# A change to a kernel

A Trainium2 kernel in raw Bass. Each change is traced through the code before it is run; then its result is given, and at the end why.

## The inputs

From the reference program:

~~~python
kernel_name = 'mk_adj_preln_d4_adj_r2_a666d0'
~~~

The reference program's inputs, by name, type and shape:

~~~text
x: float32 [4096, 128]
adj: float32 [4096, 4096]
L0_gnn_kernel: float32 [128, 128]
L0_gnn_bias: float32 [128]
L1_gnn_W1: float32 [128, 128]
L1_gnn_b1: float32 [128]
L1_gnn_W2: float32 [128, 128]
L1_gnn_b2: float32 [128]
L2_gnn_weight: float32 [3, 128, 128]
L2_gnn_bias: float32 [128]
L3_gnn_weight: float32 [128, 128]
~~~

## The kernel

This version passes the check below.

~~~python
from contextlib import ExitStack
import numpy as np
import concourse.bass as bass
from concourse import mybir
F32 = mybir.dt.float32
F32R = mybir.dt.float32r
ACT = mybir.ActivationFunctionType
ALU = mybir.AluOpType
N = 4096
P = 128
BANK = 512
SEG = 1024
SEGS = N // SEG
TILES = N // P
SUB = SEG // P
PRODUCTS = 6
EPS = 1e-5
WEIGHTS = 7
BIASES = 4
WHOLE = [15, 31]
SPLIT = [j for j in range(TILES) if j not in WHOLE]
RAW_SLOTS = 6
SPLIT_SLOTS = 5
LOADS = len(SPLIT) // RAW_SLOTS
AHEAD = 5
assert len(SPLIT) % RAW_SLOTS == 0 and len(SPLIT) % SPLIT_SLOTS == 0
assert all((j + 1) % (2 * SUB) == 0 for j in WHOLE)
SUMMED = {0: (5, 9, 13, 15, 20, 25, 28, 31), 1: (0, 3, 7, 21, 29), 2: (2, 8, 10, 14, 19, 23), 4: (4, 6, 12, 17, 22, 27, 30), 5: (1, 11, 16, 18, 24, 26)}
SUM_ENDS = (2, 5)
assert sorted(sum(SUMMED.values(), ())) == list(range(TILES))
START = -1
NORMED = (START, 0, 2, 4)
PLAIN = (1, 3)
NORM = [("center", 6), ("square", 10), ("variance", 12), ("weight", 12), ("deviation", 17), ("inverse_deviation", 17), ("scale", 19), ("scale_rest", 20), ("split_high", 21), ("split_low", 22)]
WEIGHT_ONLY = [("evacuate", 4), ("weight", 6), ("split_high", 11), ("split_low", 12)]
STEPS = {
    0: [("evacuate", 4), ("residual", 5)] + NORM,
    1: WEIGHT_ONLY,
    2: [("evacuate", 4), ("residual", 5)] + NORM
       + [("diagonal", 22), ("broadcast", 25), ("normed", 29)],
    3: WEIGHT_ONLY,
    4: [("residual", 5)] + NORM,
    5: [("copy_degree", 2), ("divide", 5)],
}
START_STEPS = {
    1: [("deviation", 4), ("inverse_deviation", 3), ("scale", 4), ("scale_rest", 4),
        ("split_high", 5), ("split_low", 5)],
    2: [("center", 1), ("square", 6), ("variance", 6), ("weight", 6), ("deviation", 10),
        ("inverse_deviation", 10), ("scale", 11), ("scale_rest", 11), ("split_high", 12),
        ("split_low", 12)],
    3: [("center", 8), ("square", 13), ("variance", 13), ("weight", 13), ("deviation", 17),
        ("inverse_deviation", 17), ("scale", 18), ("scale_rest", 19), ("split_high", 20),
        ("split_low", 20)],
}
OWN_STEPS = {
    2: [("degree", 26), ("keep_degree", 30)],
    5: [("degree", 26), ("inverse_degree", 29), ("inverse_diagonal", 30),
        ("spread_degree", 30)],
}
def steps_after(p, q, j):
    first = isinstance(q, int)
    if p == 0 and first:
        steps = [(s, START, quarter) for quarter in START_STEPS
                 for s, at in START_STEPS[quarter] if at == j]
    else:
        kind, done = (p - 1, SEGS - 1) if first else (p, q - 1)
        steps = [(s, kind, done) for s, at in STEPS[kind] if at == j]
    return steps + [(s, p, q) for s, at in OWN_STEPS.get(p, []) if at == j]
def epilogues_before(kinds, kind):
    return SEGS * sum(k in kinds for k in range(START, kind))
def build(nc, adj_tiles, x_t, weights, biases, out_t):
    ctx = ExitStack()
    with ctx:
        def sbuf(name, shape, dtype=F32):
            return ctx.enter_context(nc.sbuf_tensor(name, shape, dtype))
        def psum(name, shape):
            return ctx.enter_context(nc.psum_tensor(name, shape, F32))
        def semaphore(name):
            return ctx.enter_context(nc.semaphore(name))
        g_high = [sbuf(f"g_high{i}", [P, N], F32R) for i in range(2)]
        g_low = [sbuf(f"g_low{i}", [P, N], F32R) for i in range(2)]
        g_whole = [sbuf(f"g_whole{i}", [P, len(WHOLE) * P]) for i in range(2)]
        x = sbuf("x", [P, N])
        h2 = sbuf("h2", [P, N])
        kept = sbuf("kept", [P, len(WHOLE), N])
        raw = sbuf("raw", [P, RAW_SLOTS, SEG])
        a_high = sbuf("a_high", [P, SPLIT_SLOTS, SEG], F32R)
        a_low = sbuf("a_low", [P, SPLIT_SLOTS, SEG], F32R)
        scratch = sbuf("scratch", [P, SEG])
        h = sbuf("h", [P, SEG])
        w = sbuf("w", [P, WEIGHTS, P])
        b = sbuf("b", [P, BIASES])
        identity = sbuf("identity", [P, P])
        centering = sbuf("centering", [P, P])
        ones = sbuf("ones", [P, P])
        average = sbuf("average", [P, 1])
        eps = sbuf("eps", [P, 1])
        std = sbuf("std", [P, SUB])
        rstd = sbuf("rstd", [P, SUB])
        degrees = sbuf("degrees", [P, SEGS * SUB])
        inverse = sbuf("inverse", [P, SUB])
        acc = psum("acc", [P, 2, SEG])
        centered = psum("centered", [P, SEG])
        g_psum = psum("g_psum", [P, SEG])
        raw_loaded = [semaphore(f"raw_loaded{i}") for i in range(RAW_SLOTS)]
        kept_loaded = [semaphore(f"kept_loaded{i}") for i in range(len(WHOLE))]
        x_loaded = [semaphore(f"x_loaded{i}") for i in range(SEGS)]
        small_loaded = semaphore("small_loaded")
        zeroed = semaphore("zeroed")
        identity_made = semaphore("identity_made")
        constants_made = semaphore("constants_made")
        weights_made = semaphore("weights_made")
        high_ready = semaphore("high_ready")
        low_ready = semaphore("low_ready")
        tile_added = semaphore("tile_added")
        tile_used = semaphore("tile_used")
        evacuated = semaphore("evacuated")
        x_ready = semaphore("x_ready")
        center_done = semaphore("center_done")
        square_ready = semaphore("square_ready")
        relu_ready = semaphore("relu_ready")
        variance_done = semaphore("variance_done")
        std_ready = semaphore("std_ready")
        rstd_ready = semaphore("rstd_ready")
        weight_done = semaphore("weight_done")
        scaled = semaphore("scaled")
        g_high_ready = semaphore("g_high_ready")
        g_whole_ready = semaphore("g_whole_ready")
        g_ready = semaphore("g_ready")
        diagonal_ready = semaphore("diagonal_ready")
        broadcast_done = semaphore("broadcast_done")
        h2_ready = semaphore("h2_ready")
        h2_used = semaphore("h2_used")
        degree_done = semaphore("degree_done")
        degree_kept = semaphore("degree_kept")
        degree_summed = semaphore("degree_summed")
        inverse_ready = semaphore("inverse_ready")
        inverse_diagonal_ready = semaphore("inverse_diagonal_ready")
        spread_done = semaphore("spread_done")
        spread_ready = semaphore("spread_ready")
        divided = semaphore("divided")
        out_ready = semaphore("out_ready")
        out_stored = semaphore("out_stored")
        W0, W1, W2, K0, K1, K2, W3 = (w[:, i, :] for i in range(7))
        TWICE_K2, K0_LESS_K2 = K2, K0
        WEIGHT = {START: W0, 0: W1, 1: W2, 2: TWICE_K2, 3: identity[:], 4: W3}
        def columns(tensor, q, first=0, size=SEG):
            return tensor[:, bass.ds(q * SEG + first, size)]
        def each_sub(ap):
            return ap.rearrange("p (s f) -> p s f", s=SUB)
        def tile_count(p, q, j):
            return (p * SEGS + q) * TILES + j + 1
        def split_count(p, q, j):
            return (p * SEGS + q) * len(SPLIT) + SPLIT.index(j % TILES) + 1 - (
                len(SPLIT) if j < 0 else 0)
        def added_count(p, q, j):
            if j < 0:
                owner = p - 1 if isinstance(q, int) else p
                return added_count(p, q, 0) - (0 in SUMMED.get(p, ())) - sum(
                    i > j + TILES for i in SUMMED.get(owner, ()))
            before = SEGS * sum(len(SUMMED[i]) for i in range(p) if i in SUMMED)
            return before + q * len(SUMMED.get(p, ())) + sum(i <= j for i in SUMMED.get(p, ()))
        def raw_tile(j):
            return raw[:, SPLIT.index(j) % RAW_SLOTS, :]
        def whole_tile(q, j):
            return kept[:, WHOLE.index(j), bass.ds(q * SEG, SEG)]
        def wait_whole(engine, p, q, j):
            if p == 0:
                engine.wait_ge(kept_loaded[WHOLE.index(j)], 16 * (q + 1))
        def start_buffers(kind, q):
            if kind == START and q % 2:
                return acc[:, 1, :], h2[:, 2 * SEG:3 * SEG], h2[:, 3 * SEG:4 * SEG]
            return centered[:], scratch[:], h[:]
        def run_segments(engine, segment):
            for p in range(PRODUCTS):
                segment(p, 0)
                with engine.Fori(1, SEGS) as q:
                    segment(p, q)
        block = ctx.enter_context(nc.Block())
        @block.sync
        def _(sp):
            def segment(p, q):
                first = isinstance(q, int)
                for j in range(TILES):
                    source = adj_tiles[bass.ds(q * TILES + j, 1), :, :].rearrange("t p c -> (t p) c")
                    if j in WHOLE:
                        if p == 0:
                            sp.dma_start(whole_tile(q, j), source).then_inc(
                                kept_loaded[WHOLE.index(j)], 16)
                        continue
                    k = SPLIT.index(j)
                    if p or not first or k >= RAW_SLOTS:
                        before = SPLIT[k - RAW_SLOTS] - (TILES if k < RAW_SLOTS else 0)
                        owner = p - 1 if k < RAW_SLOTS and first else p
                        if before % TILES in SUMMED.get(owner, ()):
                            sp.wait_ge(tile_added, added_count(p, q, before))
                        else:
                            sp.wait_ge(low_ready, split_count(p, q, before))
                    sp.dma_start(raw_tile(j), source).then_inc(raw_loaded[k % RAW_SLOTS], 16)
            sp.dma_start(columns(x, 0), columns(x_t, 0)).then_inc(x_loaded[0], 16)
            run_segments(sp, segment)
        @block.gpsimd
        def _(pool):
            nc.gpsimd.memset(identity[:], 0.0).then_inc(zeroed, 1)
            pool.wait_ge(zeroed, 1)
            nc.gpsimd.affine_select(out=identity[:], in_=identity[:], compare_op=ALU.not_equal,
                                    fill=1.0, base=0, pattern=[[-1, P]],
                                    channel_multiplier=1).then_inc(identity_made, 1)
            with pool.Fori(0, SEGS) as q:
                pool.wait_ge(out_ready, q + 1)
                pool.dma_start(columns(out_t, q), columns(x, q)).then_inc(out_stored, 16)
                pool.wait_ge(out_stored, (q + 1) * 16)
        @block.scalar
        def _(act):
            act.dma_start(columns(x, 1), columns(x_t, 1)).then_inc(x_loaded[1], 16)
            act.dma_start(w[:], weights).then_inc(small_loaded, 16)
            act.dma_start(b[:], biases).then_inc(small_loaded, 16)
            for q in range(2, SEGS):
                act.dma_start(columns(x, q), columns(x_t, q)).then_inc(x_loaded[q], 16)
            act.wait_ge(constants_made, 1)
            nc.scalar.activation(std[:, 0:1], eps[:], ACT.Sqrt)
            def evacuate(kind, q):
                act.wait_ge(tile_used, tile_count(kind, q, TILES - 1))
                y = acc[:, q % 2, :]
                if kind == 3:
                    step = nc.scalar.activation(h[:], y, ACT.Copy)
                else:
                    bias = b[:, kind:kind + 1]
                    step = nc.scalar.activation(h[:] if kind == 1 else scratch[:], y, ACT.Relu, bias=bias)
                step.then_inc(evacuated, 1)
            def square(kind, q):
                e = epilogues_before(NORMED, kind) + q
                act.wait_ge(center_done, e + 1)
                source, squared, positive = start_buffers(kind, q)
                if kind == START and q == 2:
                    act.wait_ge(g_ready, q)
                nc.scalar.activation(squared, source, ACT.Square).then_inc(square_ready, 1)
                nc.scalar.activation(positive, source, ACT.Relu).then_inc(relu_ready, 1)
            def deviation(kind, q):
                e = epilogues_before(NORMED, kind) + q
                act.wait_ge(variance_done, e + 1)
                nc.scalar.activation(std[:], start_buffers(kind, q)[0][:, 0:SUB], ACT.Sqrt,
                                     bias=eps[:]).then_inc(std_ready, 1)
            def scale(kind, q, subs=range(SUB // 2)):
                act.wait_ge(weight_done, (kind + 1) * SEGS + q + 1)
                act.wait_ge(rstd_ready, epilogues_before(NORMED, kind) + q + 1)
                if kind == START and q:
                    act.wait_ge(g_ready, q)
                for s in subs:
                    nc.scalar.activation(each_sub(scratch[:])[:, s, :], each_sub(g_psum[:])[:, s, :],
                                         ACT.Copy, scale=rstd[:, s:s + 1]).then_inc(scaled, 1)
            def scale_rest(kind, q):
                scale(kind, q, range(SUB // 2, SUB))
            def split_high(kind, q):
                if kind in NORMED:
                    act.wait_ge(scaled, SUB * (epilogues_before(NORMED, kind) + q + 1))
                    source = scratch
                else:
                    act.wait_ge(weight_done, (kind + 1) * SEGS + q + 1)
                    source = g_psum
                nc.scalar.activation(g_whole[(kind + 1) % 2][:, bass.ds(q // 2 * P, P)],
                                     source[:, SEG - P:SEG], ACT.Copy).then_inc(g_whole_ready, 1)
                nc.scalar.activation(columns(g_high[(kind + 1) % 2], q), source[:],
                                     ACT.Copy).then_inc(g_high_ready, 1)
            def diagonals(out, column):
                for s in range(SUB):
                    step = nc.scalar.activation(each_sub(out)[:, s, :], identity[:], ACT.Copy,
                                                scale=column[:, s:s + 1])
                return step
            def diagonal(kind, q):
                diagonals(columns(h2, q), rstd).then_inc(diagonal_ready, 1)
            def inverse_diagonal(kind, q):
                act.wait_ge(inverse_ready, q + 1)
                diagonals(scratch[:], inverse).then_inc(inverse_diagonal_ready, 1)
            def copy_degree(kind, q):
                act.wait_ge(spread_done, q + 1)
                nc.scalar.activation(h[:], centered[:], ACT.Copy).then_inc(spread_ready, 1)
            steps = dict(evacuate=evacuate, square=square, deviation=deviation, scale=scale,
                         scale_rest=scale_rest, split_high=split_high,
                         diagonal=diagonal, inverse_diagonal=inverse_diagonal,
                         copy_degree=copy_degree)
            def split_tile(p, q, j):
                k = SPLIT.index(j)
                act.wait_ge(raw_loaded[k % RAW_SLOTS], 16 * ((p * SEGS + q) * LOADS + k // RAW_SLOTS + 1))
                if p or not isinstance(q, int) or k >= SPLIT_SLOTS:
                    before = SPLIT[k - SPLIT_SLOTS] - (TILES if k < SPLIT_SLOTS else 0)
                    act.wait_ge(tile_used, tile_count(p, q, before))
                nc.scalar.activation(a_high[:, k % SPLIT_SLOTS, :], raw_tile(j),
                                     ACT.Copy).then_inc(high_ready, 1)
            def segment(p, q):
                for j in range(TILES):
                    if j in SPLIT and (p or not isinstance(q, int) or j >= AHEAD):
                        split_tile(p, q, j)
                    for step, kind, done in steps_after(p, q, j):
                        if step in steps:
                            steps[step](kind, done)
            square(START, 0)
            for j in range(2):
                split_tile(0, 0, j)
            deviation(START, 0)
            square(START, 1)
            scale(START, 0)
            scale_rest(START, 0)
            split_high(START, 0)
            for j in range(2, AHEAD):
                split_tile(0, 0, j)
            act.wait_ge(weights_made, 2)
            run_segments(act, segment)
            copy_degree(PRODUCTS - 1, SEGS - 1)
        @block.vector
        def _(dve):
            nc.vector.memset(ones[:], 1.0)
            nc.vector.memset(average[:], 1.0 / P)
            nc.vector.memset(eps[:], EPS)
            dve.wait_ge(identity_made, 1)
            nc.vector.tensor_scalar(centering[:], identity[:], 1.0 / P, None,
                                    ALU.subtract).then_inc(constants_made, 1)
            dve.wait_ge(small_loaded, 32)
            nc.vector.tensor_tensor(K0_LESS_K2, K0, K2, ALU.subtract).then_inc(weights_made, 1)
            dve.wait_ge(weights_made, 1)
            nc.vector.tensor_scalar(TWICE_K2, K2, 2.0, None, ALU.mult).then_inc(weights_made, 1)
            def residual(kind, q):
                if kind == 4:
                    dve.wait_ge(tile_used, tile_count(kind, q, TILES - 1))
                    step = nc.vector.scalar_tensor_tensor(columns(x, q), acc[:, q % 2, :], b[:, 3:4],
                                                          columns(x, q), ALU.add, ALU.add)
                else:
                    dve.wait_ge(evacuated, kind * SEGS + q + 1)
                    step = nc.vector.tensor_tensor(columns(x, q), columns(x, q), scratch[:], ALU.add)
                step.then_inc(x_ready, 1)
            def inverse_deviation(kind, q):
                e = epilogues_before(NORMED, kind) + q
                dve.wait_ge(std_ready, e + 1)
                if kind == START and q:
                    dve.wait_ge(scaled, SUB * q)
                nc.vector.reciprocal(rstd[:], std[:]).then_inc(rstd_ready, 1)
                dve.wait_ge(rstd_ready, e + 1)
            def split_low(kind, q):
                dve.wait_ge(g_high_ready, (kind + 1) * SEGS + q + 1)
                source = scratch if kind in NORMED else g_psum
                nc.vector.tensor_tensor(columns(g_low[(kind + 1) % 2], q), source[:],
                                        columns(g_high[(kind + 1) % 2], q).bitcast(F32),
                                        ALU.subtract).then_inc(g_ready, 1)
            def normed(kind, q):
                dve.wait_ge(broadcast_done, q + 1)
                nc.vector.tensor_tensor(columns(h2, q), h[:], centered[:], ALU.mult).then_inc(h2_ready, 1)
            def keep_degree(p, q):
                dve.wait_ge(degree_done, SUM_ENDS.index(p) * SEGS + q + 1)
                mine = degrees[:, bass.ds(q * SUB, SUB)]
                if p == 2:
                    step = nc.vector.tensor_copy(mine, g_psum[:, 0:SUB])
                else:
                    dve.wait_ge(degree_kept, SEGS + q)
                    step = nc.vector.tensor_tensor(mine, mine, g_psum[:, 0:SUB], ALU.add)
                step.then_inc(degree_kept, 1)
            def inverse_degree(p, q):
                dve.wait_ge(degree_done, SUM_ENDS.index(p) * SEGS + q + 1)
                nc.vector.tensor_tensor(inverse[:], degrees[:, bass.ds(q * SUB, SUB)],
                                        centered[:, 0:SUB], ALU.add).then_inc(degree_summed, 1)
                dve.wait_ge(degree_summed, q + 1)
                nc.vector.reciprocal(inverse[:], inverse[:]).then_inc(inverse_ready, 1)
            def divide(p, q):
                dve.wait_ge(tile_used, tile_count(p, q, TILES - 1))
                dve.wait_ge(spread_ready, q + 1)
                nc.vector.tensor_tensor(scratch[:], acc[:, q % 2, :], h[:],
                                        ALU.mult).then_inc(divided, 1)
                dve.wait_ge(divided, q + 1)
                nc.vector.tensor_tensor(columns(x, q), columns(x, q), scratch[:],
                                        ALU.add).then_inc(out_ready, 1)
            def add_tile(p, q, j):
                mine = SUMMED[p]
                if j in WHOLE:
                    wait_whole(dve, p, q, j)
                tile = whole_tile(q, j) if j in WHOLE else raw_tile(j)
                sums = acc[:, 1 - q % 2, :] if p == 3 else columns(h2, q)
                if p in (0, 3, 4) and j == mine[0]:
                    if p == 3:
                        dve.wait_ge(evacuated, 3 * SEGS + q)
                    if p == 4:
                        dve.wait_ge(h2_used, q + 1)
                    step = nc.vector.tensor_copy(sums, tile)
                else:
                    dve.wait_ge(tile_added, added_count(p, q, j) - 1)
                    out = sums
                    if p in SUM_ENDS and j == mine[-1]:
                        out = scratch[:]
                        if p < 5 or isinstance(q, int):
                            dve.wait_ge(g_ready, (p + 1) * SEGS + q)
                    step = nc.vector.tensor_tensor(out, sums, tile, ALU.add)
                step.then_inc(tile_added, 1)
            steps = dict(residual=residual, inverse_deviation=inverse_deviation, split_low=split_low,
                         normed=normed, keep_degree=keep_degree,
                         inverse_degree=inverse_degree, divide=divide)
            def split_tile(p, q, j):
                dve.wait_ge(high_ready, split_count(p, q, j))
                slot = SPLIT.index(j) % SPLIT_SLOTS
                nc.vector.tensor_tensor(a_low[:, slot, :], raw_tile(j), a_high[:, slot, :].bitcast(F32),
                                        ALU.subtract).then_inc(low_ready, 1)
            def segment(p, q):
                for j in range(TILES):
                    if j in SPLIT and (p or not isinstance(q, int) or j >= AHEAD):
                        split_tile(p, q, j)
                    if j in SUMMED.get(p, ()):
                        add_tile(p, q, j)
                    for step, kind, done in steps_after(p, q, j):
                        if step in steps:
                            steps[step](kind, done)
            for j in range(2):
                split_tile(0, 0, j)
            inverse_deviation(START, 0)
            split_low(START, 0)
            for j in range(2, AHEAD):
                split_tile(0, 0, j)
            run_segments(dve, segment)
            divide(PRODUCTS - 1, SEGS - 1)
        @block.tensor
        def _(pe):
            pe.wait_ge(constants_made, 1)
            def halves(out, lhsT, rhs, start=True, stop=True):
                for s in range(0, SEG, BANK):
                    last = nc.tensor.matmul(out[:, s:s + BANK], lhsT, rhs(s), start=start, stop=stop)
                return last
            def center(kind, q):
                e = epilogues_before(NORMED, kind) + q
                if kind > START or q > 1:
                    pe.wait_ge(std_ready, e if kind > START else q - 1)
                if kind == START:
                    pe.wait_ge(x_loaded[q], 16)
                else:
                    pe.wait_ge(x_ready, epilogues_before((0, 2, 4), kind) + q + 1)
                halves(start_buffers(kind, q)[0], centering[:], lambda s: columns(x, q, s, BANK)).then_inc(center_done, 1)
            def variance(kind, q):
                e = epilogues_before(NORMED, kind) + q
                pe.wait_ge(square_ready, e + 1)
                pe.wait_ge(relu_ready, e + 1)
                out, squared, _ = start_buffers(kind, q)
                for s in range(SUB):
                    last = nc.tensor.matmul(out[:, s:s + 1], squared[:, s * P:s * P + P], average[:],
                                            start=True, stop=True)
                last.then_inc(variance_done, 1)
            def weight(kind, q):
                if kind in PLAIN:
                    pe.wait_ge(evacuated, kind * SEGS + q + 1)
                if kind == START and q:
                    pe.wait_ge(scaled, SUB * q)
                source = start_buffers(kind, q)[2]
                for s in range(SUB):
                    rows = g_psum[:, s * P:s * P + P]
                    if kind == 3:
                        last = nc.tensor.transpose(rows, source[:, s * P:s * P + P], identity[:])
                    else:
                        last = nc.tensor.matmul(rows, source[:, s * P:s * P + P], WEIGHT[kind],
                                                start=True, stop=True)
                last.then_inc(weight_done, 1)
            def broadcast(kind, q):
                pe.wait_ge(diagonal_ready, q + 1)
                halves(centered, ones[:], lambda s: columns(h2, q, s, BANK)).then_inc(broadcast_done, 1)
            def degree(p, q):
                pe.wait_ge(tile_added, added_count(p, q, SUMMED[p][-1]))
                if p == 5 and isinstance(q, int):
                    pe.wait_ge(std_ready, SEGS * len(NORMED))
                out = centered if p == 5 else g_psum
                for s in range(SUB):
                    last = nc.tensor.matmul(out[:, s:s + 1], scratch[:, s * P:s * P + P], ones[:, 0:1],
                                            start=True, stop=True)
                last.then_inc(degree_done, 1)
            def spread_degree(p, q):
                pe.wait_ge(inverse_diagonal_ready, q + 1)
                halves(centered, ones[:], lambda s: scratch[:, s:s + BANK]).then_inc(spread_done, 1)
            steps = dict(center=center, variance=variance, weight=weight, broadcast=broadcast,
                         degree=degree, spread_degree=spread_degree)
            def segment(p, q):
                first = isinstance(q, int)
                y = acc[:, q % 2, :]
                for j in range(TILES):
                    if first and j % SUB == 0:
                        pe.wait_ge(g_ready, p * SEGS + j // SUB + 1)
                    if j in WHOLE:
                        wait_whole(pe, p, q, j)
                        tile = whole_tile(q, j)
                        i = WHOLE.index(j)
                        step = halves(y, g_whole[p % 2][:, i * P:i * P + P],
                                      lambda s: tile[:, s:s + BANK],
                                      start=False, stop=j == TILES - 1)
                    else:
                        slot = SPLIT.index(j) % SPLIT_SLOTS
                        high = g_high[p % 2][:, j * P:j * P + P]
                        low = g_low[p % 2][:, j * P:j * P + P]
                        pe.wait_ge(low_ready, split_count(p, q, j))
                        for part, a, g in ((0, a_high, high), (1, a_low, high), (2, a_high, low)):
                            for s in range(0, SEG, BANK):
                                step = nc.tensor.matmul(y[:, s:s + BANK], g, a[:, slot, s:s + BANK],
                                                        start=j == 0 and part == 0, stop=False)
                    step.then_inc(tile_used, 1)
                    if p in (3, 4) and j == 0:
                        pe.wait_ge(h2_ready, q + 1)
                        step = halves(y, K1 if p == 3 else K0_LESS_K2,
                                      lambda s: columns(h2, q, s, BANK), start=False, stop=False)
                        if p == 4:
                            step.then_inc(h2_used, 1)
                    for step, kind, done in steps_after(p, q, j):
                        if step in steps:
                            steps[step](kind, done)
            center(START, 0)
            center(START, 1)
            variance(START, 0)
            pe.wait_ge(weights_made, 2)
            weight(START, 0)
            variance(START, 1)
            weight(START, 1)
            run_segments(pe, segment)
def kernel(x, adj, L0_gnn_kernel, L0_gnn_bias, L1_gnn_W1, L1_gnn_b1, L1_gnn_W2, L1_gnn_b2,
           L2_gnn_weight, L2_gnn_bias, L3_gnn_weight):
    import concourse.bacc as bacc
    from concourse.bass_utils import run_bass_kernel_spmd
    nc = bacc.Bacc("TRN2", target_bir_lowering=False, num_devices=1)
    arrays = {}
    def give(name, array):
        arrays[name] = np.ascontiguousarray(array)
        return nc.dram_tensor(name, arrays[name].shape, F32, kind="ExternalInput").ap()
    tiles = np.asarray(adj).reshape(SEGS, SEG, TILES, P).transpose(0, 2, 3, 1)
    adj_tiles = give("adj_tiles", tiles.reshape(SEGS * TILES, P, SEG))
    x_t = give("x_t", np.asarray(x).T)
    chebyshev = np.asarray(L2_gnn_weight)
    matrices = [L0_gnn_kernel, L1_gnn_W1, L1_gnn_W2, chebyshev[0], chebyshev[1], chebyshev[2], L3_gnn_weight]
    weights = give("weights", np.stack([np.asarray(m) for m in matrices], axis=1))
    vectors = [L0_gnn_bias, L1_gnn_b1, L1_gnn_b2, L2_gnn_bias]
    biases = give("biases", np.stack([np.asarray(v) for v in vectors], axis=1))
    out_t = nc.dram_tensor("out_t", (P, N), F32, kind="ExternalOutput").ap()
    build(nc, adj_tiles, x_t, weights, biases, out_t)
    result = run_bass_kernel_spmd(nc, [arrays], core_ids=[0])
    return np.ascontiguousarray(result.results[0]["out_t"].T)
~~~

## The check

Each version is built for the chip and then run in the instruction-level simulator with its race detector on. The run must end, and the outputs must be finite and agree with the reference within bounds. A version can fail by a data race, a semaphore race, a deadlock, NaN or inf, wrong values, a read of memory that it has not written, or a refusal by the build. The simulator fills memory that was never written with NaN and refuses most reads of bytes that still belong to an earlier tile.

## Change 1, to the kernel above

~~~diff
--- before.py
+++ after.py
@@ -31,13 +31,13 @@
 START = -1
 NORMED = (START, 0, 2, 4)
 PLAIN = (1, 3)
-NORM = [("center", 6), ("square", 10), ("variance", 12), ("weight", 12), ("deviation", 17), ("inverse_deviation", 17), ("scale", 19), ("scale_rest", 20), ("split_high", 21), ("split_low", 22)]
+NORM = [("center", 5), ("square", 10), ("variance", 12), ("weight", 12), ("deviation", 17), ("inverse_deviation", 16), ("scale", 18), ("scale_rest", 18), ("split_high", 20), ("split_low", 21)]
 WEIGHT_ONLY = [("evacuate", 4), ("weight", 6), ("split_high", 11), ("split_low", 12)]
 STEPS = {
     0: [("evacuate", 4), ("residual", 5)] + NORM,
     1: WEIGHT_ONLY,
     2: [("evacuate", 4), ("residual", 5)] + NORM
-       + [("diagonal", 22), ("broadcast", 25), ("normed", 29)],
+       + [("diagonal", 24), ("broadcast", 28), ("normed", 31)],
     3: WEIGHT_ONLY,
     4: [("residual", 5)] + NORM,
     5: [("copy_degree", 2), ("divide", 5)],
@@ -223,6 +223,7 @@
                 act.wait_ge(tile_used, tile_count(kind, q, TILES - 1))
                 y = acc[:, q % 2, :]
                 if kind == 3:
+                    act.wait_ge(h2_ready, SEGS)
                     step = nc.scalar.activation(h[:], y, ACT.Copy)
                 else:
                     bias = b[:, kind:kind + 1]
~~~

### Trace

1. Hunk one, `NORM`: `center` 6→5 (PE, bank pair `centered`), `inverse_deviation` 17→16 (DVE, `rstd`), `scale` 19→18 and `scale_rest` 20→18 (ACT, `g_psum`→`scratch`), `split_high` 21→20, `split_low` 22→21. Same hunk, kind 2: `diagonal` 22→24 (ACT, `h2`), `broadcast` 25→28 (PE, `centered`), `normed` 29→31 (DVE, reads `h` and `centered`, writes `h2`). Hunk two: `act.wait_ge(h2_ready, SEGS)` before the kind 3 write of `h`.

2. `center` at 5. It waits `x_ready`, produced by `residual` on DVE, also at 5. Can PE block itself? `tile_used` for tile 5 is incremented before the steps. `residual` needs `evacuated`, from ACT at j=4, which needs only tile 31 of the previous segment. DVE at 5 first does `split_tile(5)`, needing ACT's `high_ready` for 5, whose slot 0 needs tile 0 used. PE has passed that. No cycle. For kind 4, `residual` waits `tile_used` of the previous segment, also behind PE.

3. Can `center` overwrite live `centered`? Its wait `std_ready, e` covers the previous `deviation` read: kind 0 q=0 needs 4, kind 4 q=0 needs 12, each the count of earlier epilogues. The `normed` read is a DVE read. VectorE is strict FIFO, and the later `residual` raises `x_ready`, on which `center` waits. In segment (2,2), `normed(2,0)` sat at j=31 of (2,1), ahead of `residual(2,1)` at j=5 of (2,2). Closed for kind 2's loop trips.

4. `inverse_deviation` at 16 while `deviation` stays at ACT 17. Does DVE at 16 starve ACT at 17? ACT's `split_tile(17)` has k=16: its raw slot needs k=10 (tile 10) released by DVE, and its split slot needs k=11 (tile 11) used by PE. DVE has already split tile 16, so DVE holds up neither. `deviation` needs `variance` at PE 12, which needs `square` at ACT 10. The wait resolves. Overwriting `rstd` is safe, because `std_ready` comes from ACT after the earlier `scale` and `diagonal` reads.

5. `scale` and `scale_rest` at 18 wait `weight_done` (PE 12) and `rstd_ready` (DVE 16). They overwrite squares in `scratch`, which `variance` had finished reading, through `variance_done`→`std_ready`→`rstd_ready`. `split_high` at 20 waits all eight `scaled` increments, and `split_low` at 21 waits `g_high_ready`. In a first segment PE at j=24 needs `g_ready` = 4p+4, supplied by DVE 21 for p = 1, 3 and 5. In (2,q) the last degree add at 23 writes `scratch` after waiting `g_ready` 12+q; `split_low(2,q-1)` gives exactly 12+q, and for q=0 kind 1 gives 12.

6. `diagonal(2,q-1)` at 24 writes `h2` column block q-1. The degree sums of that block ended one segment earlier at j=23; in (2,q) the adds use block q. ACT reaches it after `split_high`, whose `scaled` wait follows `rstd_ready`. `broadcast` at PE 28 waits `diagonal_ready`, so it follows ACT's `deviation` read of `centered`. `degree` at 26 uses `g_psum`, a different tensor. DVE at 31 waits `broadcast_done`; `keep_degree` at 30 precedes it and waits only PE 26. No cycle.

7. Consumers of `normed`: PE in (3,q) at j=0 waits `h2_ready, q+1`. For q=0 the producer is (2,1) j=31; for q=3 it is (3,0) j=31, and (3,3) is later. Satisfied.

8. The tail: `normed(2,3)` at (3,0) j=31 reads `h`, and `evacuate(3,0)` at (3,1) j=4 writes `h`. With `normed` at 29, the split of tile 30 followed it on DVE, so `tile_used` for 31 implied it. At 31 no split follows (31 is in `WHOLE`), so that chain is gone. Is the gap open? The new `h2_ready, SEGS` needs four increments, the fourth being `normed(2,3)`. It orders the write. That increment needs only PE (3,0) j=28 and ACT j=24, both before ACT's wait, so no deadlock. Only `normed` increments the semaphore, so the threshold is unambiguous.

9. Other `h` writers after `normed`: for q=0..2 the next is `square(2,q+1)` at ACT 10, behind `center_done`, itself behind `x_ready` as in step 3. `evacuate(2,·)` writes `scratch`, not `h`. In p=3 nothing rewrites `centered` until `center(4,0)` at (4,1), again behind `x_ready`.

10. Evacuation into `scratch` for kinds 0 and 2: the previous `split_low` at 21 precedes the split of tile 30 on DVE, hence `tile_used` 31; `degree` at PE 26 also precedes it. In p=5, `split_low(4,3)` at 21 gives `g_ready` 24, the value the add at 26 awaits.

11. No fault was found. The riskiest access is `evacuate(3,0)` writing `h` against the late `normed(2,3)`; `act.wait_ge(h2_ready, SEGS)` closes it. The arithmetic is unaltered, so a pass is expected.

Verdict before the run: it passes the check (chance of passing: 93 in 100).

### Result

The version passed the check.

## Why change 1 passed

A near version failed with a data race:

~~~text
RaceCondition: Single-core race (core 0)
WRITE(h) without proper synchronization with prior op READ(h) which is DVE instruction #516, but this WRITE is only synchronized with DVE instructions through #515.
Prior Instruction I-5344 : DVE TensorTensor wait:S[broadcast_done]>=4 out=[dt.float32@h2_set+3072:[[4096, 128], [1, 1024]]] in=[dt.float32@h_set:[[1024, 128], [1, 1024]], dt.float32@centered_set:[[1024, 128], [1, 1024]]] op=AluOpType.mult  update:S[h2_ready]++1
Current Instruction I-3638 : ACT Activation out=[dt.float32@h_set:[[1024, 128], [1, 1024]]] in=[dt.float32@acc_set:R[Activation_tmp_3636][[2048, 128], [1, 1024]], 0, 1, 0] func=ActivationFunctionType.Copy  update:S[evacuated]++1
~~~

From that version to this one:

~~~diff
--- before.py
+++ after.py
@@ -32,5 +32,5 @@
 NORMED = (START, 0, 2, 4)
 PLAIN = (1, 3)
-NORM = [("center", 6), ("square", 10), ("variance", 12), ("weight", 12), ("deviation", 17), ("inverse_deviation", 17), ("scale", 19), ("scale_rest", 20), ("split_high", 21), ("split_low", 22)]
+NORM = [("center", 5), ("square", 10), ("variance", 12), ("weight", 12), ("deviation", 17), ("inverse_deviation", 16), ("scale", 18), ("scale_rest", 18), ("split_high", 20), ("split_low", 21)]
 WEIGHT_ONLY = [("evacuate", 4), ("weight", 6), ("split_high", 11), ("split_low", 12)]
 STEPS = {
@@ -38,5 +38,5 @@
     1: WEIGHT_ONLY,
     2: [("evacuate", 4), ("residual", 5)] + NORM
-       + [("diagonal", 24), ("broadcast", 27), ("normed", 31)],
+       + [("diagonal", 24), ("broadcast", 28), ("normed", 31)],
     3: WEIGHT_ONLY,
     4: [("residual", 5)] + NORM,
@@ -224,4 +224,5 @@
                 y = acc[:, q % 2, :]
                 if kind == 3:
+                    act.wait_ge(h2_ready, SEGS)
                     step = nc.scalar.activation(h[:], y, ACT.Copy)
                 else:
~~~

The riskiest point is `normed(2,3)`, which reads `h` on VectorE at j=31 of (3,0), against `evacuate(3,0)`, which overwrites `h` on ScalarE at j=4 of (3,1).

In the kernel before change 1 `normed` stood at 29. VectorE's split of tile 30 followed it, PE needed that split's `low_ready`, and so `tile_used` for tile 31, which `evacuate` awaits, implied that `h` had been read. At 31 nothing carries that order. Tile 31 is in `WHOLE`, so PE waits for no VectorE split there.

`act.wait_ge(h2_ready, SEGS)` restores the order: only `normed` increments `h2_ready`, and its fourth increment is `normed(2,3)`. It cannot deadlock, because that `normed` needs only `broadcast` at PE 28 and `diagonal` at ACT 24, both earlier.

The near version has `normed` at 31 without that line. Its message names this pair: the TensorTensor waiting `broadcast_done]>=4` and writing `h2_set+3072`, which is q=3, against the ACT Copy that updates `evacuated`, synchronized only through #515 when #516 is the reader. The near version also differs in `NORM` and in `broadcast` (27 against 28), but neither change supplies an order between these two accesses. The deciding rule, that a write needs a wait implying the earlier read on another engine, comes from the message and the code.

On a chip. No chip run of this version is shown, and a pass in the simulator leaves that open.

The trace in hindsight. Step 8 decided it: it found the lost `tile_used` chain and the wait that replaces it, and the near version's message names the same pair.

One clause is false. Step 9: "In p=3 nothing rewrites `centered` until `center(4,0)`". Segment (3,0) runs `center(2,3)` at 5, `variance(2,3)` at 12 and `broadcast(2,3)` at 28, all writing `centered`. The claim holds only after `broadcast(2,3)`, which covers the span that matters, the one after `normed(2,3)`.

The recounted values stand: `std_ready` 4 and 12, `g_ready` 12+q and 24, and k=16 for tile 17. The pass settles, for the simulator, the moved steps' freedom from deadlock. No step rested on left-out lines.

To carry over. When a step moves later in a hand-scheduled loop, check whether a later instruction on its engine still lets a downstream wait imply that it has finished; if not, the next writer of its inputs on another engine needs a wait that implies it, such as one on that step's own semaphore.
